# A change to a kernel

A Trainium2 kernel in raw Bass. Each change is traced through the code before it is run; then its result is given, and at the end why.

## The inputs

The reference program's inputs, by name, type and shape:

~~~text
r_dense_proj: float32 [512, 128]
ids: int32 [512, 26]
tbl_0: float32 [1000, 128]
tbl_1: float32 [1000, 128]
tbl_2: float32 [1250, 128]
tbl_3: float32 [125000, 128]
tbl_4: float32 [12500, 128]
tbl_5: float32 [12500, 128]
tbl_6: float32 [1000, 128]
tbl_7: float32 [1000, 128]
tbl_8: float32 [12500, 128]
tbl_9: float32 [12500, 128]
tbl_10: float32 [12500, 128]
tbl_11: float32 [12500, 128]
tbl_12: float32 [12500, 128]
tbl_13: float32 [1250, 128]
tbl_14: float32 [12500, 128]
tbl_15: float32 [1250, 128]
tbl_16: float32 [12500, 128]
tbl_17: float32 [1250, 128]
tbl_18: float32 [1000, 128]
tbl_19: float32 [1000, 128]
tbl_20: float32 [1000, 128]
tbl_21: float32 [1000, 128]
tbl_22: float32 [1000, 128]
tbl_23: float32 [1000, 128]
tbl_24: float32 [1000, 128]
tbl_25: float32 [1000, 128]
W_top1: float32 [607, 512]
b_top1: float32 [512]
W_top2: float32 [512, 256]
b_top2: float32 [256]
W_top3: float32 [256, 1]
~~~

## The kernel

This version passes the check below.

~~~python
import concourse.bass as bass
from concourse import mybir
from contextlib import ExitStack
BATCH = 512
DIM = 128
TABLES = 26
VECS = TABLES + 1
TILE = 128
TILES = BATCH // TILE
HALF = TILE // 2
HID1 = 512
HID2 = 256
S1 = HID1 // 128
S2 = HID2 // 128
QUADS = 4
PER_QUAD = HALF // QUADS
CHUNKS = 4
LAYERS = [[(27, 23), (10, 7)],
          [(27, 0), (14, 11)],
          [(27, 4), (19, 15), (4, 0)],
          [(27, 8), (22, 19), (7, 3)]]
PICKED = 8
PICK_ROWS = 1000
PER_PART = 8
PICK_PARTS = PICK_ROWS // PER_PART
PIECE = PER_PART // 2
GATHERED = TABLES - PICKED
GROUPS = [(f, min(4, GATHERED - f)) for f in range(0, GATHERED, 4)]
NG = len(GROUPS)
WARM_UPS = 13
TURNS_AFTER = {2: [(0, 0)], 3: [(0, 1)], 4: [(0, 2), (0, 3)], 5: [(0, 4), (1, 0)], 6: [(1, 1)], 7: [(1, 2)]}
BATCHES = [(0, 256), (256, 128), (384, 128)]
def build_dlrm(nc, a, y_out):
    fp32 = mybir.dt.float32
    fp32r = mybir.dt.float32r
    fp16 = mybir.dt.float16
    bf16 = mybir.dt.bfloat16
    i32 = mybir.dt.int32
    ALU = mybir.AluOpType
    ACT = mybir.ActivationFunctionType
    ctx = ExitStack()
    with ctx:
        def sb(name, shape, dt=fp32):
            return ctx.enter_context(nc.sbuf_tensor(name, shape, dt))
        def bank(name):
            return ctx.enter_context(nc.psum_tensor(name, [128, 512], fp32))
        def sem(name):
            return ctx.enter_context(nc.semaphore(name))
        ids = sb("ids", [128, TILES, GATHERED], i32)
        rows = [sb(f"rows{i}", [128, GATHERED, DIM]) for i in range(2)]
        vecs = sb("vecs", [128, BATCH, VECS])
        dense = sb("dense", [128, BATCH])
        pairs = sb("pairs", [128, CHUNKS, BATCH])
        w1 = sb("w1", [128, CHUNKS, HID1])
        w1_dense = sb("w1_dense", [128, HID1])
        w1_dense2 = sb("w1_dense2", [128, 2, HID1])
        w2 = sb("w2", [128, S1, HID2])
        w3 = sb("w3", [128, S2])
        b1 = sb("b1", [128, S1])
        b2 = sb("b2", [128, S2])
        identity = sb("identity", [128, 128])
        h1 = sb("h1", [128, S1, 256])
        h2 = sb("h2", [128, S2, 256])
        y = sb("y", [1, BATCH])
        minus_first = sb("minus_first", [PICK_PARTS, 1])
        pick_ids = [sb(f"pick_ids{i}", [PICK_PARTS, BATCH], i32) for i in range(2)]
        offset = [sb(f"offset{i}", [PICK_PARTS, BATCH], fp16) for i in range(2)]
        table = [sb(f"table{i}", [PICK_PARTS, PER_PART, DIM]) for i in range(2)]
        table_hi = [sb(f"table_hi{i}", [PICK_PARTS, PER_PART, DIM], fp32r) for i in range(2)]
        table_lo = [sb(f"table_lo{i}", [PICK_PARTS, PER_PART, DIM], fp32r) for i in range(2)]
        distance = sb("distance", [PICK_PARTS, BATCH], fp16)
        warm = sb("warm", [1, 2])
        blank = sb("blank", [128, 512], bf16)
        one = sb("one", [PICK_PARTS, 1])
        minus_last = sb("minus_last", [PICK_PARTS, 1])
        onehot = [sb(f"onehot{i}", [PICK_PARTS, PIECE, BATCH], fp32r) for i in range(2)]
        turned = [bank(f"turned{i}") for i in range(2)]
        gram = [bank(f"gram{i}") for i in range(2)]
        shared = [bank(f"shared{i}") for i in range(2)]
        h2_sum = bank("h2_sum")
        y_sum = bank("y_sum")
        ids_in = sem("ids_in")
        first_in = sem("first_in")
        dense_in = sem("dense_in")
        w1_in = sem("w1_in")
        w1d_in = sem("w1d_in")
        w2_in = sem("w2_in")
        small_in = sem("small_in")
        pick_ids_in = [sem(f"pick_ids_in{i}") for i in range(2)]
        table_in = [sem(f"table_in{i}") for i in range(2)]
        rows_in = [[sem(f"rows_in{i}_{g}") for g in range(NG)] for i in range(2)]
        ident_zero = sem("ident_zero")
        ident_ready = sem("ident_ready")
        pairs_zero = sem("pairs_zero")
        w1_dense_ready = sem("w1_dense_ready")
        dense_placed = sem("dense_placed")
        table_hi_ready = sem("table_hi_ready")
        table_lo_ready = sem("table_lo_ready")
        offset_ready = sem("offset_ready")
        onehot_ready = sem("onehot_ready")
        distance_ready = sem("distance_ready")
        last_onehot_ready = sem("last_onehot_ready")
        warm_zero = sem("warm_zero")
        blank_zero = sem("blank_zero")
        piece_used = sem("piece_used")
        picked_placed = sem("picked_placed")
        turned_ready = sem("turned_ready")
        turned_placed = sem("turned_placed")
        gram_ready = sem("gram_ready")
        layer_act = sem("layer_act")
        layer_dve = sem("layer_dve")
        pairs_act = sem("pairs_act")
        pairs_dve = sem("pairs_dve")
        h1_sum_ready = sem("h1_sum_ready")
        h1_ready = sem("h1_ready")
        h2_sum_ready = sem("h2_sum_ready")
        h2_ready = sem("h2_ready")
        y_sum_ready = sem("y_sum_ready")
        y_ready = sem("y_ready")
        y_stored = sem("y_stored")
        block = ctx.enter_context(nc.Block())
        def load_pick_ids(eng, u):
            if u >= 2:
                eng.wait_ge(offset_ready, u - 1)
            eng.dma_start(pick_ids[u % 2][:, :], a["pick_ids"][u:u + 1, :].to_broadcast([PICK_PARTS, BATCH])
                          ).then_inc(pick_ids_in[u % 2], 16)
        def load_table(eng, u):
            if u >= 2:
                eng.wait_ge(table_hi_ready, u - 1)
                eng.wait_ge(table_lo_ready, u - 1)
            eng.dma_start(table[u % 2][:, :, :],
                          a[f"tbl_{GATHERED + u}"].rearrange("(p r) d -> p r d", r=PER_PART)
                          ).then_inc(table_in[u % 2], 16)
        @block.sync
        def _(sp):
            sp.dma_start(ids[:, :, :], a["ids"]).then_inc(ids_in, 16)
            load_table(sp, 0)
            load_pick_ids(sp, 1)
            load_table(sp, 1)
            sp.dma_start(dense[:, :], a["dense_t"]).then_inc(dense_in, 16)
            for u in range(2, PICKED):
                load_pick_ids(sp, u)
                load_table(sp, u)
            sp.dma_start(w1_dense2[:, :, :], a["w1_dense"]).then_inc(w1d_in, 16)
            sp.dma_start(w1[:, :, :], a["w1_pairs"]).then_inc(w1_in, 16)
            sp.dma_start(b1[:, :], a["b1"]).then_inc(small_in, 16)
            sp.dma_start(b2[:, :], a["b2"]).then_inc(small_in, 16)
            sp.dma_start(w3[:, :], a["w3"]).then_inc(small_in, 16)
            sp.dma_start(w2[:, :, :], a["w2"]).then_inc(w2_in, 16)
            sp.wait_ge(y_ready, len(BATCHES))
            sp.dma_start(y_out, y[:, :]).then_inc(y_stored, 16)
            sp.wait_ge(y_stored, 16)
        @block.gpsimd
        def _(pool):
            nc.gpsimd.memset(identity[:, :], 0.0).then_inc(ident_zero, 1)
            pool.wait_ge(ident_zero, 1)
            nc.gpsimd.affine_select(out=identity[:, :], in_=identity[:, :], compare_op=ALU.not_equal,
                                    fill=1.0, base=0, pattern=[[-1, 128]],
                                    channel_multiplier=1).then_inc(ident_ready, 1)
            pool.wait_ge(ids_in, 16)
            for t in range(TILES):
                for g, (f0, n) in enumerate(GROUPS):
                    if t >= 2:
                        pool.wait_ge(turned_ready, NG * (t - 2) + g + 1)
                    for f in range(f0, f0 + n):
                        pool.indirect_dma_start(
                            rows[t % 2][:, f, :], None, a[f"tbl_{f}"],
                            bass.IndirectOffsetOnAxis(ids[:, t, f:f + 1], 0)).then_inc(rows_in[t % 2][g], 16)
        @block.tensor
        def _(pe):
            def pick(u):
                if u >= 2:
                    pe.wait_ge(picked_placed, u - 1)
                for half in range(2):
                    for part in range(2):
                        if half == 0 and part == 0:
                            pe.wait_ge(table_hi_ready, u + 1)
                        if half == 0 and part == 1:
                            pe.wait_ge(table_lo_ready, u + 1)
                        side = (table_hi, table_lo)[part][u % 2]
                        for k in range(PIECE):
                            c = half * PIECE + k
                            if part == 0 and c < PER_PART - 1:
                                pe.wait_ge(onehot_ready, (PER_PART - 1) * u + c + 1)
                            elif part == 0:
                                pe.wait_ge(last_onehot_ready, u + 1)
                            last = nc.tensor.matmul(shared[u % 2][:, :], side[:, c, :], onehot[half][:, k, :],
                                                    start=c == 0 and part == 0,
                                                    stop=c == PER_PART - 1 and part == 1)
                    last.then_inc(piece_used, 1)
            def turn(t, g):
                k = t * NG + g
                f0, n = GROUPS[g]
                pe.wait_ge(rows_in[t % 2][g], 16 * n * (t // 2 + 1))
                if k >= 2:
                    pe.wait_ge(turned_placed, k - 1)
                for u in range(n):
                    last = nc.tensor.transpose(turned[k % 2][:, u * 128:(u + 1) * 128],
                                               rows[t % 2][:, f0 + u, :], identity[:, :])
                last.then_inc(turned_ready, 1)
            def products(t, half):
                if half == 0:
                    pe.wait_ge(turned_placed, NG * (t + 1))
                if t == 0 and half == 0:
                    pe.wait_ge(dense_placed, 1)
                    pe.wait_ge(picked_placed, PICKED)
                if t >= 1:
                    pe.wait_ge(pairs_act, 2 * t + half - 1)
                    pe.wait_ge(pairs_dve, 2 * t + half - 1)
                for i in range(PER_QUAD):
                    for j in range(QUADS):
                        x = vecs[:, t * TILE + half * HALF + PER_QUAD * j + i, :]
                        last = nc.tensor.matmul(gram[half][32 * j:32 * j + VECS, i * VECS:(i + 1) * VECS],
                                                x, x, start=True, stop=True)
                last.then_inc(gram_ready, 1)
            def layer1(b, slices=range(S1)):
                b0, n = BATCHES[b]
                cols = slice(b0, b0 + n)
                if b == 0:
                    pe.wait_ge(dense_in, 16)
                    pe.wait_ge(w1_in, 16)
                    pe.wait_ge(w1_dense_ready, 1)
                for s in slices:
                    if S1 * b + s >= 2:
                        pe.wait_ge(h1_ready, S1 * b + s - 1)
                    o = slice(s * 128, (s + 1) * 128)
                    out = shared[s % 2][:, (s // 2) * n:(s // 2) * n + n]
                    nc.tensor.matmul(out, w1_dense[:, o], dense[:, cols], start=True, stop=False)
                    if s == 0:
                        pe.wait_ge(pairs_act, (b0 + n) // HALF)
                        pe.wait_ge(pairs_dve, (b0 + n) // HALF)
                    for c in range(CHUNKS):
                        last = nc.tensor.matmul(out, w1[:, c, o], pairs[:, c, cols],
                                                start=False, stop=c == CHUNKS - 1)
                    last.then_inc(h1_sum_ready, 1)
            def layer2(b):
                b0, n = BATCHES[b]
                if b == 0:
                    pe.wait_ge(w2_in, 16)
                else:
                    pe.wait_ge(h2_ready, b)
                for o in range(S2):
                    for s in range(S1):
                        if o == 0:
                            pe.wait_ge(h1_ready, S1 * b + s + 1)
                        last = nc.tensor.matmul(h2_sum[:, o * n:(o + 1) * n],
                                                w2[:, s, o * 128:(o + 1) * 128], h1[:, s, b0 % 256:b0 % 256 + n],
                                                start=s == 0, stop=s == S1 - 1)
                last.then_inc(h2_sum_ready, 1)
            def layer3(b):
                b0, n = BATCHES[b]
                if b == 0:
                    pe.wait_ge(small_in, 48)
                else:
                    pe.wait_ge(y_ready, b)
                pe.wait_ge(h2_ready, b + 1)
                for o in range(S2):
                    last = nc.tensor.matmul(y_sum[0:1, 0:n], w3[:, o:o + 1], h2[:, o, b0 % 256:b0 % 256 + n],
                                            start=o == 0, stop=o == S2 - 1)
                last.then_inc(y_sum_ready, 1)
            pe.wait_ge(blank_zero, 1)
            for _ in range(WARM_UPS):
                nc.tensor.matmul(y_sum[:, :], blank[:, 0:128], blank[:, :], start=True, stop=True)
            for u in range(PICKED):
                pick(u)
                if u == 0:
                    pe.wait_ge(ident_ready, 1)
                for t, g in TURNS_AFTER.get(u, []):
                    turn(t, g)
            products(0, 0)
            turn(1, 3)
            products(0, 1)
            turn(1, 4)
            products(1, 0)
            products(1, 1)
            turn(2, 0)
            turn(2, 1)
            layer1(0, [0, 1])
            turn(2, 2)
            turn(2, 3)
            layer1(0, [2, 3])
            turn(2, 4)
            layer2(0)
            products(2, 0)
            turn(3, 0)
            turn(3, 1)
            products(2, 1)
            turn(3, 2)
            turn(3, 3)
            layer3(0)
            layer1(1, [0, 1])
            turn(3, 4)
            products(3, 0)
            products(3, 1)
            layer1(1, [2, 3])
            layer1(2, [0, 1])
            layer2(1)
            layer1(2, [2, 3])
            layer3(1)
            layer2(2)
            layer3(2)
        def place_pairs(eng, copy, h, js, layer_sem):
            def put(layer, q):
                rows_n, first = LAYERS[q][layer]
                for j in js:
                    src = gram[h % 2][32 * j:32 * j + rows_n, 0:PER_QUAD * VECS]
                    b0 = h * HALF + PER_QUAD * j
                    last = copy(pairs[32 * q:32 * q + rows_n, :, b0:b0 + PER_QUAD],
                                src.rearrange("n (i m) -> n m i", m=VECS)[:, first:first + CHUNKS, :])
                return last
            for q in range(QUADS):
                last = put(0, q)
            last.then_inc(layer_sem, 1)
            eng.wait_ge(layer_sem, 2 * h + 1)
            put(1, 2)
            put(1, 3).then_inc(layer_sem, 1)
            put(1, 0)
            put(1, 1)
            eng.wait_ge(layer_sem, 2 * h + 2)
            put(2, 2)
            return put(2, 3)
        @block.scalar
        def _(act):
            def place_turned(t, g):
                k = t * NG + g
                f0, n = GROUPS[g]
                act.wait_ge(turned_ready, k + 1)
                nc.scalar.copy(vecs[:, t * TILE:(t + 1) * TILE, 1 + f0:1 + f0 + n].rearrange("d b n -> d n b"),
                               turned[k % 2][:, 0:n * 128].rearrange("d (n b) -> d n b", n=n)
                               ).then_inc(turned_placed, 1)
            def find_offset(u):
                act.wait_ge(pick_ids_in[u % 2], 16 * (u // 2 + 1))
                if u >= 2:
                    act.wait_ge(onehot_ready, (PER_PART - 1) * (u - 1))
                nc.scalar.activation(offset[u % 2][:, :], pick_ids[u % 2][:, :], ACT.Identity,
                                     bias=minus_first[:, 0:1]).then_inc(offset_ready, 1)
            def last_chunk(u):
                if u == 0:
                    act.wait_ge(offset_ready, 1)
                else:
                    act.wait_ge(offset_ready, u + 1)
                    act.wait_ge(piece_used, 2 * u)
                    act.wait_ge(last_onehot_ready, u)
                nc.scalar.activation(distance[:, :], offset[u % 2][:, :], ACT.Abs, bias=minus_last[:, 0:1]
                                     ).then_inc(distance_ready, 1)
                act.wait_ge(distance_ready, u + 1)
                nc.scalar.activation(onehot[1][:, PIECE - 1, :], distance[:, :], ACT.Relu, bias=one[:, 0:1], scale=-1.0
                                     ).then_inc(last_onehot_ready, 1)
            def split_table(u):
                act.wait_ge(table_in[u % 2], 16 * (u // 2 + 1))
                if u >= 2:
                    act.wait_ge(piece_used, 2 * (u - 1))
                nc.scalar.copy(table_hi[u % 2][:, :, :], table[u % 2][:, :, :]).then_inc(table_hi_ready, 1)
            def place_picked(u):
                act.wait_ge(piece_used, 2 * (u + 1))
                nc.scalar.copy(vecs[:, :, 1 + GATHERED + u], shared[u % 2][:, :]).then_inc(picked_placed, 1)
            def act_pairs(h):
                act.wait_ge(gram_ready, h + 1)
                place_pairs(act, nc.scalar.copy, h, (0, 2), layer_act).then_inc(pairs_act, 1)
            def relu1(b, slices=range(S1)):
                b0, n = BATCHES[b]
                for s in slices:
                    act.wait_ge(h1_sum_ready, S1 * b + s + 1)
                    nc.scalar.activation(h1[:, s, b0 % 256:b0 % 256 + n], shared[s % 2][:, (s // 2) * n:(s // 2) * n + n],
                                         ACT.Relu, bias=b1[:, s:s + 1]).then_inc(h1_ready, 1)
            load_pick_ids(act, 0)
            act.dma_start(minus_first[:, :], a["minus_first"]).then_inc(first_in, 16)
            act.wait_ge(warm_zero, 3)
            nc.scalar.activation(warm[:, 1:2], warm[:, 0:1], ACT.Relu)
            split_table(0)
            last_chunk(0)
            act.wait_ge(first_in, 16)
            find_offset(1)
            split_table(1)
            act.wait_ge(dense_in, 16)
            nc.scalar.copy(vecs[:, :, 0], dense[:, :]).then_inc(dense_placed, 1)
            find_offset(2)
            for u in range(PICKED):
                if 1 <= u and u + 2 < PICKED:
                    find_offset(u + 2)
                place_picked(u)
                if u + 1 < PICKED:
                    last_chunk(u + 1)
                if u + 2 < PICKED:
                    split_table(u + 2)
                for t, g in TURNS_AFTER.get(u, []):
                    place_turned(t, g)
            act.wait_ge(pairs_zero, 1)
            act_pairs(0)
            place_turned(1, 3)
            place_turned(1, 4)
            act_pairs(1)
            act_pairs(2)
            act_pairs(3)
            place_turned(2, 0)
            place_turned(2, 1)
            act.wait_ge(small_in, 48)
            relu1(0, [0, 1])
            place_turned(2, 2)
            place_turned(2, 3)
            relu1(0, [2, 3])
            place_turned(2, 4)
            act_pairs(4)
            place_turned(3, 0)
            place_turned(3, 1)
            act_pairs(5)
            place_turned(3, 2)
            place_turned(3, 3)
            relu1(1, [0, 1])
            place_turned(3, 4)
            act_pairs(6)
            act_pairs(7)
            relu1(1, [2, 3])
            relu1(2)
        @block.vector
        def _(dve):
            def relu2(b):
                b0, n = BATCHES[b]
                dve.wait_ge(h2_sum_ready, b + 1)
                for o in range(S2):
                    last = nc.vector.tensor_scalar(h2[:, o, b0 % 256:b0 % 256 + n], h2_sum[:, o * n:(o + 1) * n],
                                                   b2[:, o:o + 1], 0.0, ALU.add, ALU.max)
                last.then_inc(h2_ready, 1)
            def place_y(b):
                b0, n = BATCHES[b]
                dve.wait_ge(y_sum_ready, b + 1)
                nc.vector.tensor_copy(y[:, b0:b0 + n], y_sum[0:1, 0:n]).then_inc(y_ready, 1)
            def dve_pairs(h):
                dve.wait_ge(gram_ready, h + 1)
                place_pairs(dve, nc.vector.tensor_copy, h, (1, 3), layer_dve).then_inc(pairs_dve, 1)
            def compare(u, half):
                if u >= 1:
                    dve.wait_ge(piece_used, 2 * (u - 1) + half + 1)
                for k in range(PIECE - half):
                    nc.vector.tensor_scalar(onehot[half][:, k, :], offset[u % 2][:, :], float(half * PIECE + k),
                                            None, ALU.is_equal).then_inc(onehot_ready, 1)
            nc.vector.memset(blank[:, :], 0.0).then_inc(blank_zero, 1)
            nc.vector.memset(warm[:, :], 0.0).then_inc(warm_zero, 1)
            nc.vector.memset(one[:, :], 1.0).then_inc(warm_zero, 1)
            nc.vector.memset(minus_last[:, :], 1.0 - PER_PART).then_inc(warm_zero, 1)
            nc.vector.memset(pairs[:, :, :], 0.0).then_inc(pairs_zero, 1)
            dve.wait_ge(pick_ids_in[0], 16)
            dve.wait_ge(first_in, 16)
            nc.vector.tensor_scalar(offset[0][:, :], pick_ids[0][:, :], minus_first[:, 0:1], None,
                                    ALU.add).then_inc(offset_ready, 1)
            for u in range(PICKED):
                dve.wait_ge(offset_ready, u + 1)
                compare(u, 0)
                dve.wait_ge(table_hi_ready, u + 1)
                if u >= 2:
                    dve.wait_ge(piece_used, 2 * (u - 1))
                nc.vector.tensor_tensor(table_lo[u % 2][:, :, :], table[u % 2][:, :, :],
                                        table_hi[u % 2][:, :, :].bitcast(fp32), ALU.subtract).then_inc(table_lo_ready, 1)
                compare(u, 1)
            dve.wait_ge(w1d_in, 16)
            nc.vector.tensor_tensor(w1_dense[:, :], w1_dense2[:, 0, :], w1_dense2[:, 1, :],
                                    ALU.add).then_inc(w1_dense_ready, 1)
            dve.wait_ge(pairs_zero, 1)
            for h in range(4):
                dve_pairs(h)
            dve.wait_ge(small_in, 48)
            relu2(0)
            dve_pairs(4)
            dve_pairs(5)
            place_y(0)
            dve_pairs(6)
            dve_pairs(7)
            relu2(1)
            place_y(1)
            relu2(2)
            place_y(2)
def kernel(**inputs):
    import numpy as _np
    import concourse.bacc as _bacc
    from concourse import mybir as _mybir
    from concourse.bass_utils import run_bass_kernel_spmd as _run
    x = {k: _np.asarray(v) for k, v in inputs.items()}
    W1 = x["W_top1"]
    row_of = {}
    for n in range(VECS):
        for m in range(n + 1, VECS):
            row_of[n, m] = DIM + len(row_of)
    n_pairs = len(row_of)
    w1_pairs = _np.zeros((128, CHUNKS, HID1), W1.dtype)
    for q in range(QUADS):
        for c in range(CHUNKS):
            for n in range(VECS):
                m = [first for rows_n, first in LAYERS[q] if n < rows_n][-1] + c
                k = row_of.pop((min(n, m), max(n, m)), None)
                if k is not None:
                    w1_pairs[32 * q + n, c] = W1[k]
    assert not row_of
    ids = x["ids"]
    arrays = {
        "ids": ids[:, :GATHERED].reshape(TILES, 128, GATHERED).transpose(1, 0, 2),
        "pick_ids": ids[:, GATHERED:].T,
        "minus_first": -PER_PART * _np.arange(PICK_PARTS, dtype=_np.float32)[:, None],
        "dense_t": x["r_dense_proj"].T,
        "w1_dense": _np.stack([W1[:DIM], W1[DIM + n_pairs:]], axis=1),
        "w1_pairs": w1_pairs,
        "w2": x["W_top2"].reshape(S1, 128, HID2).transpose(1, 0, 2),
        "w3": x["W_top3"].reshape(S2, 128).T,
        "b1": x["b_top1"].reshape(S1, 128).T,
        "b2": x["b_top2"].reshape(S2, 128).T,
    }
    for f in range(TABLES):
        arrays[f"tbl_{f}"] = x[f"tbl_{f}"]
    nc = _bacc.Bacc("TRN2", target_bir_lowering=False, num_devices=1)
    arrays = {k: _np.ascontiguousarray(v) for k, v in arrays.items()}
    aps = {k: nc.dram_tensor(f"in_{k}", v.shape, _mybir.dt.from_np(v.dtype), kind="ExternalInput").ap()
           for k, v in arrays.items()}
    y_out = nc.dram_tensor("out_y", (BATCH, 1), _mybir.dt.float32, kind="ExternalOutput").ap()
    build_dlrm(nc, aps, y_out.rearrange("b o -> o b"))
    r = _run(nc, [{f"in_{k}": v for k, v in arrays.items()}], core_ids=[0])
    return r.results[0]["out_y"]
~~~

## The check

Each version is built for the chip and then run in the instruction-level simulator with its race detector on. The run must end, and the outputs must be finite and agree with the reference within bounds. A version can fail by a data race, a semaphore race, a deadlock, NaN or inf, wrong values, a read of memory that it has not written, or a refusal by the build. The simulator fills memory that was never written with NaN and refuses most reads of bytes that still belong to an earlier tile.

## Change 1, to the kernel above

~~~diff
--- before.py
+++ after.py
@@ -29,7 +29,10 @@
 NG = len(GROUPS)
 WARM_UPS = 13
 TURNS_AFTER = {2: [(0, 0)], 3: [(0, 1)], 4: [(0, 2), (0, 3)], 5: [(0, 4), (1, 0)], 6: [(1, 1)], 7: [(1, 2)]}
+PASSES = [(0, 256), (256, 128), (384, 64), (448, 64)]
 BATCHES = [(0, 256), (256, 128), (384, 128)]
+LAST_PASS = [max(p for p, (p0, _) in enumerate(PASSES) if p0 < b0 + n) for b0, n in BATCHES]
+H_COLS = 256
 def build_dlrm(nc, a, y_out):
     fp32 = mybir.dt.float32
     fp32r = mybir.dt.float32r
@@ -59,8 +62,8 @@
         b1 = sb("b1", [128, S1])
         b2 = sb("b2", [128, S2])
         identity = sb("identity", [128, 128])
-        h1 = sb("h1", [128, S1, 256])
-        h2 = sb("h2", [128, S2, 256])
+        h1 = sb("h1", [128, S1, H_COLS])
+        h2 = sb("h2", [128, S2, H_COLS])
         y = sb("y", [1, BATCH])
         minus_first = sb("minus_first", [PICK_PARTS, 1])
         pick_ids = [sb(f"pick_ids{i}", [PICK_PARTS, BATCH], i32) for i in range(2)]
@@ -213,16 +216,16 @@
                         last = nc.tensor.matmul(gram[half][32 * j:32 * j + VECS, i * VECS:(i + 1) * VECS],
                                                 x, x, start=True, stop=True)
                 last.then_inc(gram_ready, 1)
-            def layer1(b, slices=range(S1)):
-                b0, n = BATCHES[b]
+            def layer1(p, slices=range(S1)):
+                b0, n = PASSES[p]
                 cols = slice(b0, b0 + n)
-                if b == 0:
+                if p == 0:
                     pe.wait_ge(dense_in, 16)
                     pe.wait_ge(w1_in, 16)
                     pe.wait_ge(w1_dense_ready, 1)
                 for s in slices:
-                    if S1 * b + s >= 2:
-                        pe.wait_ge(h1_ready, S1 * b + s - 1)
+                    if S1 * p + s >= 2:
+                        pe.wait_ge(h1_ready, S1 * p + s - 1)
                     o = slice(s * 128, (s + 1) * 128)
                     out = shared[s % 2][:, (s // 2) * n:(s // 2) * n + n]
                     nc.tensor.matmul(out, w1_dense[:, o], dense[:, cols], start=True, stop=False)
@@ -238,13 +241,13 @@
                 if b == 0:
                     pe.wait_ge(w2_in, 16)
                 else:
-                    pe.wait_ge(h2_ready, b)
+                    pe.wait_ge(h2_ready, S2 * b)
                 for o in range(S2):
                     for s in range(S1):
                         if o == 0:
-                            pe.wait_ge(h1_ready, S1 * b + s + 1)
+                            pe.wait_ge(h1_ready, S1 * LAST_PASS[b] + s + 1)
                         last = nc.tensor.matmul(h2_sum[:, o * n:(o + 1) * n],
-                                                w2[:, s, o * 128:(o + 1) * 128], h1[:, s, b0 % 256:b0 % 256 + n],
+                                                w2[:, s, o * 128:(o + 1) * 128], h1[:, s, b0 % H_COLS:b0 % H_COLS + n],
                                                 start=s == 0, stop=s == S1 - 1)
                 last.then_inc(h2_sum_ready, 1)
             def layer3(b):
@@ -253,9 +256,9 @@
                     pe.wait_ge(small_in, 48)
                 else:
                     pe.wait_ge(y_ready, b)
-                pe.wait_ge(h2_ready, b + 1)
+                pe.wait_ge(h2_ready, S2 * (b + 1))
                 for o in range(S2):
-                    last = nc.tensor.matmul(y_sum[0:1, 0:n], w3[:, o:o + 1], h2[:, o, b0 % 256:b0 % 256 + n],
+                    last = nc.tensor.matmul(y_sum[0:1, 0:n], w3[:, o:o + 1], h2[:, o, b0 % H_COLS:b0 % H_COLS + n],
                                             start=o == 0, stop=o == S2 - 1)
                 last.then_inc(y_sum_ready, 1)
             pe.wait_ge(blank_zero, 1)
@@ -272,31 +275,32 @@
             products(0, 1)
             turn(1, 4)
             products(1, 0)
+            turn(2, 0)
             products(1, 1)
-            turn(2, 0)
             turn(2, 1)
             layer1(0, [0, 1])
             turn(2, 2)
+            layer1(0, [2])
             turn(2, 3)
-            layer1(0, [2, 3])
             turn(2, 4)
+            layer1(0, [3])
+            products(2, 0)
+            products(2, 1)
             layer2(0)
-            products(2, 0)
             turn(3, 0)
             turn(3, 1)
-            products(2, 1)
-            turn(3, 2)
-            turn(3, 3)
             layer3(0)
             layer1(1, [0, 1])
+            turn(3, 2)
+            layer1(1, [2, 3])
+            layer2(1)
+            turn(3, 3)
+            layer3(1)
             turn(3, 4)
             products(3, 0)
             products(3, 1)
-            layer1(1, [2, 3])
-            layer1(2, [0, 1])
-            layer2(1)
-            layer1(2, [2, 3])
-            layer3(1)
+            layer1(2)
+            layer1(3)
             layer2(2)
             layer3(2)
         def place_pairs(eng, copy, h, js, layer_sem):
@@ -357,11 +361,12 @@
             def act_pairs(h):
                 act.wait_ge(gram_ready, h + 1)
                 place_pairs(act, nc.scalar.copy, h, (0, 2), layer_act).then_inc(pairs_act, 1)
-            def relu1(b, slices=range(S1)):
-                b0, n = BATCHES[b]
+            def relu1(p, slices=range(S1)):
+                b0, n = PASSES[p]
                 for s in slices:
-                    act.wait_ge(h1_sum_ready, S1 * b + s + 1)
-                    nc.scalar.activation(h1[:, s, b0 % 256:b0 % 256 + n], shared[s % 2][:, (s // 2) * n:(s // 2) * n + n],
+                    act.wait_ge(h1_sum_ready, S1 * p + s + 1)
+                    nc.scalar.activation(h1[:, s, b0 % H_COLS:b0 % H_COLS + n],
+                                         shared[s % 2][:, (s // 2) * n:(s // 2) * n + n],
                                          ACT.Relu, bias=b1[:, s:s + 1]).then_inc(h1_ready, 1)
             load_pick_ids(act, 0)
             act.dma_start(minus_first[:, :], a["minus_first"]).then_inc(first_in, 16)
@@ -391,36 +396,41 @@
             place_turned(1, 4)
             act_pairs(1)
             act_pairs(2)
+            place_turned(2, 0)
             act_pairs(3)
-            place_turned(2, 0)
             place_turned(2, 1)
             act.wait_ge(small_in, 48)
             relu1(0, [0, 1])
             place_turned(2, 2)
+            relu1(0, [2])
             place_turned(2, 3)
-            relu1(0, [2, 3])
             place_turned(2, 4)
+            relu1(0, [3])
             act_pairs(4)
+            act_pairs(5)
             place_turned(3, 0)
             place_turned(3, 1)
-            act_pairs(5)
+            relu1(1, [0, 1])
             place_turned(3, 2)
+            relu1(1, [2, 3])
             place_turned(3, 3)
-            relu1(1, [0, 1])
             place_turned(3, 4)
             act_pairs(6)
             act_pairs(7)
-            relu1(1, [2, 3])
             relu1(2)
+            relu1(3)
+            act.wait_ge(h2_sum_ready, len(BATCHES))
+            b0, n = BATCHES[-1]
+            nc.scalar.activation(h2[:, 1, b0 % H_COLS:b0 % H_COLS + n], h2_sum[:, n:2 * n], ACT.Relu,
+                                 bias=b2[:, 1:2]).then_inc(h2_ready, 1)
         @block.vector
         def _(dve):
-            def relu2(b):
+            def relu2(b, parts=range(S2)):
                 b0, n = BATCHES[b]
                 dve.wait_ge(h2_sum_ready, b + 1)
-                for o in range(S2):
-                    last = nc.vector.tensor_scalar(h2[:, o, b0 % 256:b0 % 256 + n], h2_sum[:, o * n:(o + 1) * n],
-                                                   b2[:, o:o + 1], 0.0, ALU.add, ALU.max)
-                last.then_inc(h2_ready, 1)
+                for o in parts:
+                    nc.vector.tensor_scalar(h2[:, o, b0 % H_COLS:b0 % H_COLS + n], h2_sum[:, o * n:(o + 1) * n],
+                                            b2[:, o:o + 1], 0.0, ALU.add, ALU.max).then_inc(h2_ready, 1)
             def place_y(b):
                 b0, n = BATCHES[b]
                 dve.wait_ge(y_sum_ready, b + 1)
@@ -456,18 +466,16 @@
             nc.vector.tensor_tensor(w1_dense[:, :], w1_dense2[:, 0, :], w1_dense2[:, 1, :],
                                     ALU.add).then_inc(w1_dense_ready, 1)
             dve.wait_ge(pairs_zero, 1)
-            for h in range(4):
+            for h in range(6):
                 dve_pairs(h)
             dve.wait_ge(small_in, 48)
             relu2(0)
-            dve_pairs(4)
-            dve_pairs(5)
             place_y(0)
+            relu2(1)
+            place_y(1)
             dve_pairs(6)
             dve_pairs(7)
-            relu2(1)
-            place_y(1)
-            relu2(2)
+            relu2(2, [0])
             place_y(2)
 def kernel(**inputs):
     import numpy as _np
~~~

### Trace

**Step 1. The hunks.**
- Constants: `PASSES` = (0,256), (256,128), (384,64), (448,64); `LAST_PASS`; `H_COLS = 256`.
- `h1`, `h2`: shapes unchanged.
- `layer1`: indexed by pass; touches `shared[s % 2]`, `h1_ready`, `pairs_act`, `pairs_dve`, `h1_sum_ready`.
- `layer2`: waits `h2_ready >= S2*b` and `h1_ready >= S1*LAST_PASS[b]+s+1`.
- `layer3`: waits `h2_ready >= S2*(b+1)`.
- TensorE schedule reordered, `layer1(3)` added.
- `relu1`: indexed by pass.
- ScalarE schedule reordered; `relu1(3)` and one activation from `h2_sum[:, n:2 * n]` into `h2[:, 1, ...]` added.
- `relu2`: takes `parts`, increments `h2_ready` once per part.
- VectorE schedule reordered; the last `relu2` call is `relu2(2, [0])`.

**Step 2. Constants.** Batch ends are 256, 384, 512. `p0 < 256` gives pass 0, `p0 < 384` pass 1, `p0 < 512` pass 3, so `LAST_PASS = [0, 1, 3]`. In `h1`, pass 0 writes columns 0:256, pass 1 0:128, pass 2 128:192 (384 % 256), pass 3 192:256. Batch 2 reads 128:256, which passes 2 and 3 cover. `layer2(2)` waits `h1_ready >= 13..16`; ScalarE makes the increments in order, 16 in all, so 13+s implies slice s of both passes.

**Step 3. `shared` banks in `layer1`.** Global slice k = 4p+s uses bank k % 2 and waits `h1_ready >= k-1`, meaning relu of slice k-2, the previous reader of that bank, is complete.
- p=0, s=2: waits 1, writes `shared[0][:, 256:512]`.
- p=2, s=0: waits 7.
- p=3, s=3: waits 14, writes `shared[1][:, 64:128]`.

ScalarE reading slice k-1 is on the other bank. The pairs waits are (b0+n)//64 = 4, 6, 7, 8, matching halves h=0..7. First use after the picks is covered by `picked_placed >= 8` in `products(0, 0)`.

**Step 4. Can the new orders deadlock?** TensorE from `products(1,0)` against ScalarE:
- `turn(2,0)` (k=10) needs `turned_placed >= 9`, given by `place_turned(1,3)`; its rows need `turned_ready >= 1`.
- `products(1,1)` needs pairs >= 2: `act_pairs(1)` is earlier. ScalarE continues with `act_pairs(2)`, `place_turned(2,0)`, `act_pairs(3)`, `place_turned(2,1)`.
- `layer1(0,[0,1])` needs pairs 4: met. `turn(2,2)` needs 11. `layer1(0,[2])` needs `h1_ready` 1. `turn(2,3)` needs 12. `turn(2,4)` needs 13 from `place_turned(2,2)`. `layer1(0,[3])` needs 2.
- `products(2,0)` needs `turned_placed >= 15`: `place_turned(2,4)` precedes `relu1(0,[3])`. Pairs 3, then 4.
- `layer2(0)` needs `h1_ready` 4. `turn(3,0)` needs 14, `turn(3,1)` 15; gathers for t=3 need `turned_ready` 6..10.
- `layer3(0)` needs `h2_ready` 2: VectorE runs `dve_pairs(0..5)` (needs `gram_ready` 6, given by `products(2,1)`), then `relu2(0)`.
- `layer1(1)` needs pairs 6: met by both engines. `turn(3,2)` needs 16, `layer2(1)` `h1_ready` 8, `turn(3,3)` 17, `turn(3,4)` 18 from `place_turned(3,2)`.
- `layer3(1)` needs `y_ready` 1 and `h2_ready` 4; VectorE's `place_y(0)`, `relu2(1)` depend only on earlier TensorE work.
- `products(3,0)` needs 20, pairs 5; `products(3,1)` pairs 6. `layer1(2)` needs 7, `layer1(3)` 8; `place_y(1)` before `dve_pairs(6)` needs `layer3(1)`, already issued.

Every wait is met by an instruction that stands earlier in the joint order; no cycle appears.

**Step 5. Overwrites of `h1`.** Does `relu1(1)` overwrite `h1[:, s, 0:128]` while `layer2(0)` reads it? It waits `h1_sum_ready >= 5`, attached to a matmul of `layer1(1)`, issued after `layer2(0)`. The Trainium skill, TensorE: Matmul & The Clock Gate, states matmuls start and end in program order, so `layer2(0)` is complete. Passes 2 and 3 overwrite 128:256, last read by `layer2(0)`; the same ordering closes it. `layer2(1)` reads 0:128 only, disjoint.

**Step 6. `h2_ready` counts.** `relu2(0)` gives 1, 2; `relu2(1)` gives 3, 4; `relu2(2,[0])` and the ScalarE activation give 5 and 6 in either order. Waits: `layer3(0)` 2, `layer2(1)` 2, `layer3(1)` 4, `layer2(2)` 4, `layer3(2)` 6. Could the ScalarE increment help meet 4? It follows `act.wait_ge(h2_sum_ready, len(BATCHES))`, i.e. 3, produced by `layer2(2)` after its wait for 4. Nothing waits for 5, and 6 needs both. The semaphore is unambiguous.

`h2` writes: `relu2(1)` overwrites 0:128 after `h2_sum_ready >= 2`; `layer2(1)` follows `layer3(0)` in matmul order. Batch 2 writes 128:256, last read by `layer3(0)`, likewise earlier. VectorE writes `h2[:, 0, 128:256]`, ScalarE `h2[:, 1, 128:256]`: disjoint SBUF bytes. `b2` on ScalarE is covered by `act.wait_ge(small_in, 48)`. Operands are legal: PSUM fp32 in, SBUF fp32 out, pointer bias; Relu(x+b) equals add then max with 0.

**Step 7. Two readers of `h2_sum`.** `h2_sum = bank("h2_sum")` is `[128, 512]` fp32, 2048 bytes a partition: one bank. For batch 2, n=128.
- VectorE: `dve.wait_ge(h2_sum_ready, b + 1)` = 3, then reads `h2_sum[:, 0:128]`, bytes 0..511, all 128 partitions.
- ScalarE: `act.wait_ge(h2_sum_ready, 3)`, then reads `h2_sum[:, 128:256]`, bytes 512..1023, all 128 partitions.

Is either ordered after the other? Before its read ScalarE has waited only on TensorE semaphores (`h1_sum_ready` 16, `h2_sum_ready` 3). VectorE's preceding waits are `gram_ready` 8, its own `layer_dve`, and `h2_sum_ready` 3. Through TensorE, ScalarE learns only of `h2_ready` 4, which predates VectorE's read. Both reads are released by the same increment, and both engines are otherwise idle by then, since `layer2(2)` depended on `relu1(3)` and, through `layer1(3)`, on `dve_pairs(7)`.

The Trainium skill, PSUM — Partial Sum Buffer, states that two engines on one bank and one 32-partition quadrant collide, ScalarE read against VectorE read included, even at disjoint columns; colliding readers mostly get wrong data. These two reads share all four quadrants of one bank with no semaphore between them. By contrast, the `gram` readers are split by quadrant: `(0, 2)` on ScalarE and `(1, 3)` on VectorE. The new pair is an unordered PSUM bank conflict.

**Step 8. Remaining places.** `gram[half]` reuse: `products(2,1)` waits pairs 4, so h=3, the last reader of `gram[1]`, is done; `products(3,0)` waits 5 (h=4). `y_sum` reuse keeps `y_ready >= b`. `y_ready` reaches 3 for the store. No SBUF or PSUM growth.

**Step 9. Weighing.** Steps 2 to 6 and 8 close: counts match, no cycle, no unwritten read, no refused operand. One fault remains, the simultaneous ScalarE and VectorE reads of the `h2_sum` bank for batch 2, unordered on every schedule and met near the end of the run. Both accesses are reads of disjoint bytes, so values in the simulator would agree if the detector tracked bytes alone; the check counts PSUM bank conflicts as races, so the version is expected to fail there with a data race.

Verdict before the run: it fails with a data race (chance of passing: 30 in 100).

### Result

The version failed with a data race.

~~~text
PsumBankConflict: PSUM bank conflict (core 0): Activation READ(h2_sum) and the earlier DVE READ(h2_sum) both use PSUM bank 6, partitions 0-31, and nothing orders them: the earlier instruction is DVE instruction #238 and engine Activation is only synchronized with DVE instructions through #237.
Prior Instruction I-2045 : DVE TensorScalarPtr wait:S[h2_sum_ready]>=3 out=[dt.float32@h2_set+128:[[512, 128], [1, 128]]] in=[dt.float32@h2_sum_set:[[512, 128], [1, 128]], dt.float32@b2_set:[[2, 128], [1, 1]], 0] op0=AluOpType.add reverse0=False op1=AluOpType.max reverse1=False apply_transpose=False is_tensor_scalar_addr=False is_scalar_tensor_tensor=False is_tensor_tensor_scan=False negate_second_output=False  update:S[h2_ready]++1
Current Instruction I-1735 : ACT Activation wait:S[h2_sum_ready]>=3 out=[dt.float32@h2_set+384:[[512, 128], [1, 128]]] in=[dt.float32@h2_sum_set+128:[[512, 128], [1, 128]], dt.float32@b2_set+1:[[2, 128], [1, 1]], 1, 0] func=ActivationFunctionType.Relu  update:S[h2_ready]++1
~~~

## Trying a fix

Step 7 found this: DVE #238, `relu2(2, [0])`, and the added Activation read bank 6, `h2_sum`, both released at `h2_sum_ready` 3; ACT knows DVE only through #237. Another bank for ScalarE's half keeps both engines working; a wait between them would undo the split.

~~~diff
--- before.py
+++ after.py
@@ -247,5 +247,8 @@
                         if o == 0:
                             pe.wait_ge(h1_ready, S1 * LAST_PASS[b] + s + 1)
-                        last = nc.tensor.matmul(h2_sum[:, o * n:(o + 1) * n],
+                        out = h2_sum[:, o * n:(o + 1) * n]
+                        if b == len(BATCHES) - 1 and o == 1:
+                            out = turned[0][:, 0:n]
+                        last = nc.tensor.matmul(out,
                                                 w2[:, s, o * 128:(o + 1) * 128], h1[:, s, b0 % H_COLS:b0 % H_COLS + n],
                                                 start=s == 0, stop=s == S1 - 1)
@@ -422,5 +425,5 @@
             act.wait_ge(h2_sum_ready, len(BATCHES))
             b0, n = BATCHES[-1]
-            nc.scalar.activation(h2[:, 1, b0 % H_COLS:b0 % H_COLS + n], h2_sum[:, n:2 * n], ACT.Relu,
+            nc.scalar.activation(h2[:, 1, b0 % H_COLS:b0 % H_COLS + n], turned[0][:, 0:n], ACT.Relu,
                                  bias=b2[:, 1:2]).then_inc(h2_ready, 1)
         @block.vector
~~~

VectorE alone now reads `h2_sum`, and ScalarE alone reads `turned[0]`. Reusing that bank is the new risk, but `products(3, 0)` waits for `turned_placed` 20, so all its readers have finished before `layer2(2)` writes. The last matmul still raises `h2_sum_ready` after both halves, and `h2_ready` still reaches 6. No PSUM is added. A hidden fault in `layer3(2)` or `place_y(2)` remains possible but unlikely. Chance of passing: 94 in 100.

The patched version passed the check.

The run confirms that moving the second half of batch 2 to `turned[0]` removes the conflict and that no second fault shows in the check; the patched version was not run on a chip. The patch cures the fault and adds no wait, so both engines may still read at once. It gives up only the single-bank layout of `h2_sum` for the last batch, and the printed code shows no other place to mend.

## Why change 1 failed

The rule comes from the message, and the Trainium skill, PSUM — Partial Sum Buffer, agrees: two engines on one bank and quadrant collide, read against read and at disjoint columns included. On a chip, that page reports error status 1004 and mostly wrong data for overlapping readers, so the harm is real (not run). In the first kernel VectorE alone read `h2_sum`.

The trace in hindsight. The forecast was right, and step 7 decided it. Two sentences of step 7 are false: ScalarE has also waited earlier on semaphores that TensorE does not raise, VectorE's `pairs_zero` among them, and it learns through TensorE of more than `h2_ready` 4. `layer1(3)` waits `pairs_dve >= 8`, and `relu1(3)` waits for its sums, so ScalarE is ordered behind the last copy of `dve_pairs(7)`, which is likely the message's #237. The conclusion stands, since that copy still precedes the read by `relu2(2, [0])`. The result settles the doubt left open in step 9: the detector flags two reads of disjoint columns in one bank. The patched version, which leaves the order of the calls and every wait as they were, ran to the end, so the run also bears out the deadlock walk of step 4 and the `h2_ready` counts of step 6.

To carry over. When a change hands part of a PSUM evacuation to a second engine, check whether both engines' accesses fall in the same bank and 32-partition quadrant with nothing that orders one after the other; disjoint columns do not separate them.
